# A change to a kernel

A Trainium2 kernel in raw Bass. Each change is traced through the code before it is run; then its result is given, and at the end why.

## The inputs

From the reference program:

~~~python
kernel_name = 'mk_seq_preln_d1_jaxref_r8_d7b363'
_drawn_inputs = setup_inputs
def setup_inputs(seed: int=0):
    np.random.seed(seed)
    _w = jnp.asarray
    def _L0_attn_setup():
        import jax, jax.numpy as jnp
        import numpy as np
        NUM_HEADS = 16
        DIM = 128
        key = jax.random.key(seed)
        kx, kwq, kbq, kwk, kbk = jax.random.split(key, 5)
        B, N, C = (2, 256, DIM)
        s = 1.0 / np.sqrt(C)
        return {'x': jax.random.normal(kx, (B, N, C), dtype=jnp.float32), 'Wq': jax.random.normal(kwq, (C, C), dtype=jnp.float32) * s, 'bq': jax.random.normal(kbq, (C,), dtype=jnp.float32) * 0.01, 'Wk': jax.random.normal(kwk, (C, C), dtype=jnp.float32) * s, 'bk': jax.random.normal(kbk, (C,), dtype=jnp.float32) * 0.01}
    _L0_attn_in = _L0_attn_setup()
    def _L0_ffn_setup():
        import jax, jax.numpy as jnp
        import numpy as np
        D_MODEL = 128
        N_EXPERTS = 8
        TOP_K = 2
        FFN_HIDDEN = 4 * D_MODEL
        key = jax.random.key(seed)
        ks = jax.random.split(key, 6)
        def xavier(k, shape):
            fan_in, fan_out = (shape[-2], shape[-1])
            lim = jnp.sqrt(6.0 / (fan_in + fan_out))
            return jax.random.uniform(k, shape, jnp.float32, -lim, lim)
        x = jax.random.normal(ks[0], (4, 256, D_MODEL), jnp.float32)
        w_gate = xavier(ks[1], (N_EXPERTS, D_MODEL))
        W1 = xavier(ks[2], (N_EXPERTS, D_MODEL, FFN_HIDDEN))
        b1 = jnp.zeros((N_EXPERTS, FFN_HIDDEN), jnp.float32)
        W2 = xavier(ks[3], (N_EXPERTS, FFN_HIDDEN, D_MODEL))
        b2 = jnp.zeros((N_EXPERTS, D_MODEL), jnp.float32)
        return {'x': x, 'w_gate': w_gate, 'W1': W1, 'b1': b1, 'W2': W2, 'b2': b2}
    _L0_ffn_in = _L0_ffn_setup()
    _d = {'L0_attn_x': _L0_attn_in['x'], 'L0_attn_Wq': _L0_attn_in['Wq'], 'L0_attn_bq': _L0_attn_in['bq'], 'L0_attn_Wk': _L0_attn_in['Wk'], 'L0_attn_bk': _L0_attn_in['bk'], 'L0_ffn_w_gate': _L0_ffn_in['w_gate'], 'L0_ffn_W1': _L0_ffn_in['W1'], 'L0_ffn_b1': _L0_ffn_in['b1'], 'L0_ffn_W2': _L0_ffn_in['W2'], 'L0_ffn_b2': _L0_ffn_in['b2']}
    _x0 = _d['L0_attn_x']
    _d['L0_attn_x'] = jax.random.normal(jax.random.fold_in(jax.random.key(seed), 1), (4, 512, 128), dtype=_x0.dtype)
    del _x0
    return _d
def setup_inputs(seed=0):
    import zlib
    import numpy as np
    out = dict(_drawn_inputs(seed))
    spreads = {'L0_ffn_b1': (0.0, 0.1), 'L0_ffn_b2': (0.0, 0.1)}
    factors = {'L0_attn_bq': 37.686, 'L0_attn_bk': 3.684}
    for name, (base, spread) in spreads.items():
        noise = np.random.default_rng([zlib.crc32(name.encode()), seed]).standard_normal(out[name].shape)
        drawn = base * np.exp(spread * noise) if base else spread * noise
        out[name] = jnp.asarray(drawn.astype(out[name].dtype))
    for name, factor in factors.items():
        out[name] = (out[name] * factor).astype(out[name].dtype)
    return out
~~~

## The kernel

This version passes the check below. Parts that the changes do not touch are left out, as marked.

~~~python
from contextlib import ExitStack
import numpy as np
import concourse.bass as bass
from concourse import mybir
ALU = mybir.AluOpType
ACT = mybir.ActivationFunctionType
AX = mybir.AxisListType
F32 = mybir.dt.float32
F16 = mybir.dt.float16
U32 = mybir.dt.uint32
I32 = mybir.dt.int32
P = 128
WSCALE = 64.0
EPS = 1e-5
def preln_attention_moe(nc, x, wq, bq, wk, bk, w_gate, W1, b1, W2, b2, out):
    B, N, C = x.shape
    H, Dh = 16, C // 16
    E, _, F = W1.shape
    T = N // P
    G = H // 4
    HC = F // P
# ... lines 22 to 29 stand in the diff
    with ExitStack() as ctx:
        def sb(name, shape, dt):
            return ctx.enter_context(nc.sbuf_tensor(name, shape, dt))
        def psum(name, shape, dt):
            return ctx.enter_context(nc.psum_tensor(name, shape, dt))
        def sem(name):
            return ctx.enter_context(nc.semaphore(name))
        xs = [nc.dram_tensor(f"xs{b}", [SLOTS_B, 2 * C], F16, kind="Internal").ap() for b in range(B)]
        ys = [nc.dram_tensor(f"ys{b}", [SLOTS_B, C], F32, kind="Internal").ap() for b in range(B)]
        ident = sb("ident", [P, P], F32)
# ... lines 40 to 45 left out
        sel = sb("sel", [P, HC, P], F16)
        two = sb("two", [P, P], F16)
        thr_i = sb("thr_i", [P, E, 4], I32)
        thr = sb("thr", [P, E, 4], F32)
        blk_i = sb("blk_i", [P, NB, E], I32)
        blk = sb("blk", [P, NB, E], F32)
        wqk = sb("wqk", [P, 2 * C], F32)
        bqk = sb("bqk", [P, 2 * C], F32)
        rows = sb("rows", [E, P], F32)
# ... lines 55 to 62 stand in the diff
        ve = sb("ve", [P, 2, T], F32)
        rstd = sb("rstd", [P, 2, T], F32)
        xn = sb("xn", [P, 2, T, C], F32)
        xT = sb("xT", [P, N], F32)
        qkf = sb("qkf", [P, T, 2 * C], F32)
        q_aug = sb("q_aug", [P, T, H, 32], F16)
        k_aug = sb("k_aug", [P, T, H, 32], F16)
# ... lines 70 to 79 left out
        x2f = sb("x2f", [P, N], F32)
# ... lines 81 to 83 left out
        gexp = sb("gexp", [P, T, E], F32)
        gsum = sb("gsum", [P, T], F32)
        grec = sb("grec", [P, T], F32)
        wgt = sb("wgt", [P, B, T, 2], F32)
# ... lines 88 to 97 left out
        pos_f = sb("pos_f", [P, 2, T], F32)
        pos = sb("pos", [P, B, 2, T], U32)
        upto = sb("upto", [P, NB, E], F32)
        exp_f = sb("exp_f", [P, NB], F32)
# ... lines 102 to 115 stand in the diff
        MISC = psum("MISC", [P, N], F32)
        MISC16 = MISC[:, :].bitcast(F16)
        SM16 = [s[:, :].bitcast(F16) for s in SM]
        ST16 = [ST[:, 1, i, :].bitcast(F16) for i in range(2)]
        def q_turned(b):
            return ST16 if b == 0 else SM16
        UP = [ST[:, 0, i, :] for i in range(2)]
# ... lines 123 to 126 left out
        s_wf = [sem("s_w1"), sem("s_w2")]
        s_bst = sem("s_bst")
        s_zero = sem("s_zero")
        s_fill = sem("s_fill")
        s_rowsT = sem("s_rowsT")
        s_cols = sem("s_cols")
        s_grid = sem("s_grid")
        s_wz = sem("s_wz")
# ... lines 135 to 140 stand in the diff
        ln_ve = [sem("ln1_ve"), sem("ln2_ve")]
        ln_rstd = [sem("ln1_rstd"), sem("ln2_rstd")]
        ln_done = [sem("ln1_done"), sem("ln2_done")]
        xT_full = sem("xT_full")
# ... lines 145 to 165 left out
        ot_full = sem("ot_full")
        ot_used = sem("ot_used")
        x1_done = sem("x1_done")
        x2_full = sem("x2_full")
        x2_done = sem("x2_done")
        x2hi_done = sem("x2hi_done")
        x2lo_done = sem("x2lo_done")
        lg_full = sem("lg_full")
# ... lines 174 to 177 left out
        ex_done = sem("ex_done")
        lg_shift = sem("lg_shift")
        gexp_done = sem("gexp_done")
        scat = sem("scat")
        xg_in = [sem(f"xg_in{q}") for q in range(NQ)]
        w_in = [sem(f"w_in{i}") for i in range(RW)]
        xg_full = sem("xg_full")
# ... lines 185 to 192 stand in the diff
        gath = sem("gath")
        res_done = sem("res_done")
        out_dma = sem("out_dma")
        dve_chain = sem("dve_chain")
        pool_chain = sem("pool_chain")
# ... lines 198 to 206 stand in the diff
            rate = 4 if b <= 1 else 3
# ... lines 208 to 237 stand in the diff
        @block.sync
        def _(sp):
            sp.dma_start(xt[:, 0, :, :], x[0].rearrange("(t p) c -> p t c", p=P)).then_inc(x_in, 16)
            sp.dma_start(wqk[:, 0:C], wq).then_inc(s_w, 16)
# ... lines 242 to 250 stand in the diff
                sp.dma_start(bst[r0:r0 + 1, 1, :, :], b2.unsqueeze(0)).then_inc(s_bst, 16)
            sp.wait_ge(s_zero, 1)
            for b in range(B):
                sp.dma_start(xs[b].rearrange("(j p) c -> p j c", p=P), xg[:, :, :]).then_inc(s_fill, 16)
            def spread_k(b):
                if b == 0:
                    sp.wait_ge(s_kTm, 1)
                for n in range(2):
                    sp.wait_ge(kT_done, 2 * b + n + 1)
                    gs = slice(2 * n, 2 * n + 2)
                    for j in range(4):
                        sp.dma_start(kTm[32 * j:32 * j + 32, gs, j, :], kT[32 * j:32 * j + 32, gs, :]).then_inc(km_in[n], 16)
            def load_x(b):
                if b >= 2:
                    sp.wait_ge(x1_done, G * (b - 1))
                sp.dma_start(xt[:, b % 2, :, :], x[b].rearrange("(t p) c -> p t c", p=P)).then_inc(x_in, 16)
            def load_slots(f):
                sp.wait_ge(scat, 16 * 8 * (f + 1))
                if f >= 1:
                    sp.wait_ge(xg_full, NQ * f)
                for q in range(NQ):
                    js = slice(4 * q, min(4 * q + 4, NB))
                    sp.dma_start(xg[:, js, :], xs[f].rearrange("(j p) c -> p j c", p=P)[:, js, :]).then_inc(xg_in[q], 16)
            def fetch_weights(v):
                f, j = v // NB, v % NB
                if v == 0:
                    sp.wait_ge(s_wl, W_CHUNKS)
                    sp.wait_ge(s_bl, 2)
# ... lines 279 to 288 stand in the diff
                js = slice(4 * q, 4 * q + group_len(gq))
                sp.dma_start(ys[f].rearrange("(j p) c -> p j c", p=P)[:, js, :],
                             ysb[:, gq % 2, 0:group_len(gq), :]).then_inc(ys_out[gq % 2], 16)
            def store_out(b):
                sp.wait_ge(res_done, b + 1)
                sp.dma_start(out[b].rearrange("(t p) c -> p t c", p=P), res[:, :, :]).then_inc(out_dma, 16)
# ... lines 295 to 316 left out
            sp.wait_ge(out_dma, 16 * B)
        @block.gpsimd
        def _(pool):
            chain = [0]
            def link(ins):
                chain[0] += 1
                ins.then_inc(pool_chain, 1)
                pool.wait_ge(pool_chain, chain[0])
            def inv_sqrt(b, ln):
                pool.wait_ge(ln_ve[ln], b + 1)
                pool.tensor_tensor(rstd[:, ln, :], ve[:, ln, :], neg_half[:, :], ALU.pow).then_inc(ln_rstd[ln], 1)
            link(pool.memset(ident[:, :], 0.0))
            pool.memset(neg_half[:, :], -0.5).then_inc(s_const, 1)
            pool.affine_select(out=ident[:, :], in_=ident[:, :], compare_op=ALU.not_equal, fill=1.0,
                               base=0, pattern=[[-1, P]], channel_multiplier=1).then_inc(s_const, 1)
            pool.wait_ge(s_const, 2)
            pool.tensor_copy(ident16[:, :], ident[:, :]).then_inc(s_const, 1)
            inv_sqrt(0, 0)
            pool.memset(kTm[:, :, :, :], 0.0).then_inc(s_kTm, 1)
            link(pool.memset(v_aug[:, :, :, :], 0.0))
            pool.memset(v_aug[:, :, :, 8:9], 1.0).then_inc(s_aug_v, 1)
# ... lines 338 to 344 stand in the diff
            link(pool.memset(two[:, :], 0.0))
            pool.affine_select(out=tri[:, :], in_=tri[:, :], compare_op=ALU.is_gt, fill=0.0,
                               base=0, pattern=[[1, P]], channel_multiplier=-1)
# ... lines 348 to 369 stand in the diff
                    pool.wait_ge(pos_done, b + 1)
                    pool.wait_ge(x2lo_done, b + 1)
                    if b == 0:
                        pool.wait_ge(s_fill, 16 * B)
                pool.indirect_dma_start(out=xs[b], out_offset=bass.IndirectOffsetOnAxis(ap=pos[:, b, r, t:t + 1], axis=0),
                                        in_=x2s[:, t, :, :].rearrange("p a c -> p (a c)"), in_offset=None,
                                        bounds_check=SLOTS_B - 1).then_inc(scat, 16)
            def gather(f):
                for par in range(2):
                    pool.wait_ge(ys_out[par], 16 * (NQ // 2) * (f + 1))
                if f >= 1:
                    pool.wait_ge(res_done, f)
                for k in range(2 * T):
                    r, t = k % 2, k // 2
                    pool.indirect_dma_start(out=yg[:, t, r, :], out_offset=None, in_=ys[f],
                                            in_offset=bass.IndirectOffsetOnAxis(ap=pos[:, f, r, t:t + 1], axis=0),
                                            bounds_check=SLOTS_B - 1).then_inc(gath, 16)
            for b in range(B):
                if b >= 2:
                    gather(b - 2)
                if 1 <= b < B - 1:
                    inv_sqrt(b + 1, 0)
# ... lines 392 to 409 stand in the diff
            qv = qkf[:, :, 0:C].rearrange("p t (h d) -> p t h d", d=Dh)
            kv = qkf[:, :, C:2 * C].rearrange("p t (h d) -> p t h d", d=Dh)
            def hi_part(b, n):
                act.wait_ge(qk_done, 2 * (b + 1))
# ... lines 414 to 417 left out
                dst, src = [(k_aug[:, :, :, 0:8], kv), (k_aug[:, :, :, 8:16], kv), (q_aug[:, :, :, 0:8], qv),
                            (q_aug[:, :, :, 16:24], qv), (v_aug[:, :, :, 0:8], kv)][n]
                act.activation(dst, src, ACT.Copy).then_inc(aug_hi, 1)
            def take_kT(b, n):
                act.wait_ge(kT_full, 2 * b + n + 1)
                act.activation(kT[:, 2 * n:2 * n + 2, :].rearrange("p g n -> p (g n)"), SM16[n],
                               ACT.Copy).then_inc(kT_done, 1)
            def take_qr(b, g):
                act.wait_ge(qr_full, G * b + g + 1)
                act.activation(qT1[:, g % 2, :], MISC16[:, 0:N], ACT.Copy).then_inc(qr_done, 1)
# ... lines 428 to 433 left out
            act.activation(cols[:, :], MISC[:, 0:E], ACT.Copy).then_inc(s_cols, 1)
            take_qr(0, 0)
            def take_xg(gq):
                act.wait_ge(xg_full, gq + 1)
                n = group_len(gq)
                act.activation(xgT[:, gq % 2, 0:n, :, :].rearrange("p j a n -> p (j a n)"), MISC16[:, 0:2 * P * n],
# ... lines 440 to 448 stand in the diff
                    act.wait_ge(ys_out[gq % 2], 16 * (gq // 2))
                n = group_len(gq)
                act.activation(ysb[:, gq % 2, 0:n, :].rearrange("p j c -> p (j c)"), Y[gq % 2][:, 0:P * n],
                               ACT.Copy).then_inc(yev_done, 1)
            def gate_exp(b):
                act.wait_ge(lg_shift, b + 1)
                act.activation(gexp[:, :, :], lsh[:, :, :], ACT.Exp).then_inc(gexp_done, 1)
            def take_x2(b):
                act.wait_ge(x2_full, b + 1)
                act.activation(x2f[:, :], MISC[:, :], ACT.Copy).then_inc(x2_done, 1)
                act.wait_ge(ln_done[1], T * (b + 1))
# ... lines 460 to 465 stand in the diff
                for s in range(SLOTS):
                    for pr in range(2):
                        if s < 4 * G:
                            n = PAIRS * b + 2 * s + pr
                            act.wait_ge(st_full, n + 1)
                            if n >= 4:
                                act.wait_ge(av_step, (n - 4) // 2 + 1)
                            act.activation(probs[:, n % 4, :, :], ST[:, n % 2, :, :], ACT.Exp, scale=SCALE).then_inc(exp_done, 1)
# ... lines 474 to 484 stand in the diff
                        take_xg(NQ * (b - 1))
                    if s == 4 * G and nxt:
                        for n in range(2):
                            hi_part(b + 1, n)
                    if s % 4 == 0 and s >= 4:
                        g = s // 4 - 1
                        act.wait_ge(av_step, 4 * (G * b + g + 1))
                        act.activation(avs[:, g % 2, :], AV[:, :], ACT.Copy).then_inc(av_done, 1)
                if nxt:
                    for n in range(2, 5):
# ... lines 495 to 522 stand in the diff
                        if v + 1 == group_first(group_of(v)) + group_len(group_of(v)):
                            take_y(group_of(v))
                for v in todo[steps(b) - LAG - 1:]:
                    if v + 1 == group_first(group_of(v)) + group_len(group_of(v)):
                        take_y(group_of(v))
            gate_exp(B - 1)
        @block.vector
        def _(dve):
            chain = [0]
            def link(ins):
                chain[0] += 1
                ins.then_inc(dve_chain, 1)
                dve.wait_ge(dve_chain, chain[0])
            def ln_moments(ln, src):
                for t in range(T):
                    last = dve.bn_stats(stats[:, ln, t, :], src[:, t, :])
                link(last)
                for t in range(T):
                    last = dve.bn_aggr(mv[:, ln, t, :], stats[:, ln, t, :])
                link(last)
                dve.tensor_scalar(ve[:, ln, :], mv[:, ln, :, 1], EPS, None, ALU.add).then_inc(ln_ve[ln], 1)
            def ln_apply(b, ln, src):
                dve.wait_ge(ln_rstd[ln], b + 1)
                for t in range(T):
                    dve.tensor_scalar(xn[:, ln, t, :], src[:, t, :], mv[:, ln, t, 0:1], rstd[:, ln, t:t + 1],
                                      ALU.subtract, ALU.mult).then_inc(ln_done[ln], 1)
            def add_bias(b, n):
                dve.wait_ge(qk_full, 2 * b + n + 1)
                dve.tensor_tensor(qkf[:, 2 * n:2 * n + 2, :], SM[n][:, :].rearrange("p (t c) -> p t c", t=2),
                                  bqk[:, :].unsqueeze(1).broadcast_to([P, 2, 2 * C]), ALU.add).then_inc(qk_done, 1)
            def lo_part(b, n):
                dve.wait_ge(aug_hi, 5 * b + 2 * n + 1)
                dst, hi, c0 = [(k_aug[:, :, :, 16:24], k_aug[:, :, :, 0:8], C),
                               (q_aug[:, :, :, 8:16], q_aug[:, :, :, 0:8], 0)][n]
                dve.tensor_tensor(dst, qkf[:, :, c0:c0 + C].rearrange("p t (h d) -> p t h d", d=Dh), hi,
                                  ALU.subtract).then_inc(aug_lo, 1)
# ... lines 559 to 569 left out
                                  negate=True).then_inc(sm_max, 2)
            def take_xT(b):
                dve.wait_ge(xT_full, b + 1)
# ... lines 573 to 583 stand in the diff
                for t in range(T):
                    last = dve.max(top[:, t, :], lgs[:, t, :])
                link(last)
                for t in range(T):
                    last = dve.max_index(topi[:, t, :], top[:, t, :], lgs[:, t, :])
                link(last)
            def choose(b):
                link(dve.tensor_copy(topf[:, :, :], topi[:, :, 0:2]))
                for r in range(2):
                    last = dve.tensor_tensor(pickd[:, r, :, :], iota8[:, :].unsqueeze(1).broadcast_to([P, T, E]),
# ... lines 594 to 598 left out
                dve.tensor_tensor(lsh[:, :, :], top[:, :, :], per_tile(top[:, :, 0], E), ALU.subtract).then_inc(lg_shift, 1)
# ... lines 600 to 608 left out
            def place(b):
# ... lines 610 to 612 left out
                for r in range(2):
                    last = dve.tensor_tensor(pos_p[:, r, :, :], pickd[:, r, :, :], pos_e[:, :, :], ALU.mult)
# ... lines 615 to 617 left out
            def name_blocks(b):
                link(dve.tensor_tensor(upto[:, :, :], nblk[:, 3, E:2 * E].unsqueeze(1).broadcast_to([P, NB, E]),
                                       blk[:, :, :], ALU.is_le))
                link(dve.tensor_reduce(exp_f[:, :], upto[:, :, :], AX.X, ALU.add))
                dve.tensor_scalar(exp_i[:, b, 0:NB], exp_f[:, :], float(E - 1), None, ALU.min).then_inc(ex_done, 1)
            def gate_weights(b):
# ... lines 624 to 630 stand in the diff
                if b >= 1:
                    dve.wait_ge(out_dma, 16 * b)
                for t in range(T):
                    last = dve.scalar_tensor_tensor(out=res[:, t, :], in0=yg[:, t, 0, :], scalar=wgt[:, b, t, 0:1],
                                                    in1=x1[:, b, t, :], op0=ALU.mult, op1=ALU.add)
                link(last)
                for t in range(T):
                    last = dve.scalar_tensor_tensor(out=res[:, t, :], in0=yg[:, t, 1, :], scalar=wgt[:, b, t, 1:2],
                                                    in1=res[:, t, :], op0=ALU.mult, op1=ALU.add)
                last.then_inc(res_done, 1)
# ... lines 641 to 661 left out
            for b in range(B):
                nxt = b + 1 < B
                for s in range(SLOTS):
# ... lines 665 to 681 left out
                    for g in range(G):
                        if s == ot_slot(g):
                            dve.wait_ge(ot_full, G * b + g + 1)
# ... lines 685 to 687 left out
                            dve.tensor_tensor(att[:, :, cols_g].rearrange("p t (j d) -> p t j d", d=Dh),
                                              ot[:, :, :, 0:8],
                                              rden[:, g % 2, :, :].unsqueeze(3).broadcast_to([P, T, 4, Dh]),
                                              ALU.mult).then_inc(ot_used, 1)
                            dve.wait_ge(ot_used, G * b + g + 1)
                            dve.tensor_tensor(x1[:, b, :, cols_g], xt[:, b % 2, :, cols_g], att[:, :, cols_g],
                                              ALU.add).then_inc(x1_done, 1)
                dve.wait_ge(x1_done, G * (b + 1))
# ... lines 696 to 701 left out
                if nxt:
                    take_qT(b + 1, 0)
                top_two(b)
# ... lines 705 to 723 stand in the diff
        @block.tensor
        def _(pe):
            def turn_x(b):
                for t in range(T):
                    pe.wait_ge(ln_done[0], T * b + t + 1)
                    last = pe.transpose(SM[0][:, P * t:P * t + P], xn[:, 0, t, :], ident[:, :])
                last.then_inc(xT_full, 1)
# ... lines 731 to 736 left out
            def turn_k(b, n):
                pe.wait_ge(aug_hi, 5 * b + 2)
                pe.wait_ge(aug_lo, 2 * b + 1)
                for g in (2 * n, 2 * n + 1):
                    for t in range(T):
                        last = pe.transpose(SM16[n][:, N * (g % 2) + P * t:N * (g % 2) + P * t + P],
                                            k_aug[:, t, 4 * g:4 * g + 4, :].rearrange("p h r -> p (h r)"), ident16[:, :])
                last.then_inc(kT_full, 1)
            def turn_q(b, n):
                pe.wait_ge(aug_hi, 5 * b + 4)
                pe.wait_ge(aug_lo, 2 * b + 2)
                if b >= 1:
                    pe.wait_ge(kT_done, 2 * b + n + 1)
                for g in (2 * n, 2 * n + 1):
                    for t in range(T):
                        last = pe.transpose(q_turned(b)[n][:, N * (g % 2) + P * t:N * (g % 2) + P * t + P],
                                            q_aug[:, t, 4 * g:4 * g + 4, :].rearrange("p h r -> p (h r)"), ident16[:, :])
                last.then_inc(qT_full, 1)
# ... lines 755 to 776 left out
            def turn_qr(b, g):
                pe.wait_ge(sm_max, SM_N * b + 16 * (g + 1))
                if g >= 2:
                    pe.wait_ge(ot_used, G * b + g - 1)
                if g == 0 and b >= 1:
                    pe.wait_ge(x2_done, b)
                    pe.wait_ge(xg_done, NQ * (b - 1))
                for t in range(T):
                    last = pe.transpose(MISC16[:, P * t:P * t + P],
                                        q_aug[:, t, 4 * g:4 * g + 4, :].rearrange("p h r -> p (h r)"), ident16[:, :])
                last.then_inc(qr_full, 1)
            def score_pair(b, s, pr):
# ... lines 789 to 792 left out
                if s == 0 and b >= 2:
                    if pr == 0:
                        pe.wait_ge(gelu_done, NB * (b - 1))
                    else:
                        pe.wait_ge(yev_done, NQ * (b - 1))
                if c == 0:
                    pe.wait_ge(qr_done, G * b + g + 1)
# ... lines 800 to 803 left out
            def values(b, s):
                g, c = s // 4, s % 4
                if c == 0 and G * b + g >= 1:
                    pe.wait_ge(av_done, G * b + g)
                if s == 0 and b >= 1:
                    pe.wait_ge(pos_done, b)
                for j in range(4):
                    pe.wait_ge(exp_done, PAIRS * b + 2 * s + j // 2 + 1)
                    last = pe.matmul(AV[32 * j:32 * j + 32, :], v_aug[:, c, 4 * g + j, :],
                                     probs[:, (2 * s + j // 2) % 4, j % 2, :], start=(c == 0), stop=(c == T - 1))
                last.then_inc(av_step, 1)
            def turn_out(b, g):
                pe.wait_ge(av_done, G * b + g + 1)
                if g >= 1:
                    pe.wait_ge(ot_used, G * b + g)
                if g + 2 <= G:
                    pe.wait_ge(qr_done, G * b + g + 2)
                if g == G - 1 and b >= 1:
                    pe.wait_ge(xg_done, NQ * (b - 1) + 1)
                for t in range(T):
                    last = pe.transpose(MISC[:, P * t:P * t + P], avs[:, g % 2, P * t:P * t + P], ident[:, :])
                last.then_inc(ot_full, 1)
            def turn_xg(gq):
                q = gq % NQ
                pe.wait_ge(xg_in[q], 16 * (gq // NQ + 1))
                if q >= 1 or gq >= NQ * (B - 1):
                    pe.wait_ge(xg_done, gq)
                for j in range(group_len(gq)):
                    for a in range(2):
# ... lines 833 to 869 stand in the diff
                flat = chosen[:, :, :].rearrange("p t e -> p (t e)")
                pe.matmul(AV[:, 64:64 + T * E], tri[:, :], flat, start=True, stop=False)
                for d in range(1, T):
                    pe.matmul(AV[:, 64 + E * d:64 + E * T], ones[:, :], flat[:, 0:E * (T - d)], start=False, stop=(d == T - 1))
                for t in range(T):
                    last = pe.matmul(AV[:, 128:128 + E], ones[:, :], chosen[:, t, :], start=(t == 0), stop=(t == T - 1))
                last.then_inc(rank_full, 1)
# ... lines 877 to 889 left out
            pe.transpose(MISC[:, 0:E], rows[:, :], ident[0:E, 0:E]).then_inc(s_rowsT, 1)
            for m in range(0, lead(0), 2):
                first_score_max(m)
            pe.wait_ge(s_cols, 1)
            turn_qr(0, 0)
            for b in range(B):
                nxt = b + 1 < B
                for s in range(SLOTS):
# ... lines 898 to 917 left out
                    if b >= 1 and s == 15:
                        pe.wait_ge(ot_used, G * b + G - 1)
# ... lines 920 to 923 left out
                    if 1 <= s <= 4 * G:
# ... lines 925 to 927 left out
                    if nxt and s == 13:
                        turn_x(b + 1)
                    if nxt and s == 14:
# ... lines 931 to 966 stand in the diff
                    for m in sm_of_step(b, i):
                        score_max(b + 1, m)
                    if i >= LAG:
                        for v in todo[i - LAG:i - LAG + 1]:
# ... lines 971 to 986 left out
~~~

## The check

Each version is built for the chip and then run in the instruction-level simulator with its race detector on. The run must end, and the outputs must be finite and agree with the reference within bounds. A version can fail by a data race, a semaphore race, a deadlock, NaN or inf, wrong values, a read of memory that it has not written, or a refusal by the build. The simulator fills memory that was never written with NaN and refuses most reads of bytes that still belong to an earlier tile. The race detector takes semaphore waits and drains, with what follows from them, as order. Queue order serves between TensorE's matmuls and transposes, except in the row-tile case below; on another engine it does not order a compute instruction's write after an earlier compute instruction's read, whatever the distance. It also counts as data races, when nothing orders them, two engines on one PSUM bank and 32-partition quadrant, reads included; two matmuls from different row tiles of one tiling mode into one bank and quadrant; and two Pool instructions in which different Q7 cores both read or both write the same 16 partitions, the cores being counted from each operand's start partition. A wait on an engine's compute instruction covers its earlier compute instructions. Most reads of SBUF or PSUM bytes last written under another tensor's name are refused, padding included.

## Change 1, to the kernel above

~~~diff
--- before.py
+++ after.py
@@ -22,8 +22,8 @@
     NB = 15
     SLOTS_B = NB * P
     NQ = 4
-    RW = 5
-    WB = 4 * F + 2 * P
+    RW = 6
+    WB = 2 * F + P
     HR = 4
     SCALE = float(C) ** -0.5
     assert C == P and Dh == 8 and N == 512
@@ -55,8 +55,11 @@
         cols = sb("cols", [P, E], F32)
         bst = sb("bst", [36, 2, E, P], F32)
         bst16 = sb("bst16", [36, 2, E, P], F16)
-        wf = sb("wf", [P, 2, E * F], F32)
+        w1 = sb("w1", [P, E, F], F32)
+        w2 = sb("w2", [P, E, F], F32)
         wpk = sb("wpk", [P, E, WB], F16)
+        b2p = sb("b2p", [P, E, P], F16)
+        wblk = sb("wblk", [P, RW, WB], F16)
         xt = sb("xt", [P, 2, T, C], F32)
         stats = sb("stats", [P, 2, T, 6], F32)
         mv = sb("mv", [P, 2, T, 2], F32)
@@ -102,14 +105,10 @@
         exp_i = sb("exp_i", [P, B, NB + 1], I32)
         xg = sb("xg", [P, NB, 2 * C], F16)
         xgT = sb("xgT", [P, 2, 4, 2, P], F16)
-        hf = sb("hf", [P, 3, F], F32)
-        hh = sb("hh", [P, HR, HC, P], F16)
-        hl = sb("hl", [P, HR, HC, P], F16)
+        hf = sb("hf", [P, HR, F], F32)
+        ysb = sb("ysb", [P, 2, 4, C], F32)
+        yg = sb("yg", [P, T, 2, C], F32)
         res = sb("res", [P, T, C], F32)
-        wf_flat = wf[:, :, :].rearrange("p a n -> p (a n)")
-        wblk = wf_flat.bitcast(F16)
-        ysb = wf_flat[:, 12 * F:14 * F].rearrange("p (q j c) -> p q j c", q=2, c=C)
-        yg = wf_flat[:, 14 * F:16 * F].rearrange("p (t r c) -> p t r c", t=T, c=C)
         SM = [psum(f"SM{i}", [P, N], F32) for i in range(2)]
         ST = psum("ST", [P, 2, 2, N], F32)
         AV = psum("AV", [P, N], F32)
@@ -135,6 +134,7 @@
         s_wfs = sem("s_wfs")
         s_wh = sem("s_wh")
         s_wl = sem("s_wl")
+        s_b16 = sem("s_b16")
         s_bh = sem("s_bh")
         s_bl = sem("s_bl")
         x_in = sem("x_in")
@@ -185,8 +185,6 @@
         xg_done = sem("xg_done")
         up_full = sem("up_full")
         gelu_done = sem("gelu_done")
-        hh_done = sem("hh_done")
-        hl_done = sem("hl_done")
         down_done = sem("down_done")
         yev_done = sem("yev_done")
         ys_out = [sem("ys_out0"), sem("ys_out1")]
@@ -198,9 +196,11 @@
         SLOTS = 4 * G + 2
         SM_N = 4 * H
         PAIRS = G * 4 * 2
-        LAG = 2
+        LAG = 1
+        SM_FROM = 4
+        X2_AT = 2
         QR = [-1, 3, 7, 11]
-        QR_AT = [8, 11, 11]
+        QR_AT = [12, 11, 11]
         def lead(b):
             return 16 if b <= 1 else 32
         def sm_of_slot(b, s):
@@ -208,30 +208,23 @@
             first_m = lead(b) + rate * s
             return list(range(first_m, min(first_m + rate, SM_N)))
         WARM = 9
-        W_CHUNKS = 2 * E
-        def w_chunk(i):
-            n, e = i // E, i % E
-            return n, e, slice(F * e, F * e + F), slice(2 * F * n, 2 * F * n + F), slice(2 * F * n + F, 2 * F * n + 2 * F)
+        W_CHUNKS = E
         def blocks_after(b):
             return range(0) if b == 0 else range(NB * (b - 1), NB * (b if b < B - 1 else B))
         def steps(b):
-            return max(len(blocks_after(b)) + LAG, 9)
+            return max(len(blocks_after(b)) + LAG, 13)
         def sm_of_step(b, i):
             if b == B - 1:
                 return []
-            return list(range(2 * i, min(2 * i + 2, lead(b + 1))))
+            rate = 2 if b == 0 else 3
+            first_m = rate * (i - SM_FROM)
+            return list(range(first_m, min(first_m + rate, lead(b + 1)))) if i >= SM_FROM else []
         def group_of(v):
             return NQ * (v // NB) + v % NB // 4
         def group_len(gq):
             return 4 if gq % NQ < NQ - 1 else NB - 4 * (NQ - 1)
         def group_first(gq):
             return NB * (gq // NQ) + 4 * (gq % NQ)
-        def scatters_at(b, i):
-            if b == 0:
-                return range(8) if i == 7 else range(0)
-            if b == B - 1:
-                return range(2 * (i - 6), 2 * (i - 6) + 2) if 6 <= i < 10 else range(0)
-            return range(i - 6, i - 5) if 6 <= i < 14 else range(0)
         def ot_slot(g):
             return 4 * g + 6 if g < G - 1 else SLOTS - 1
         block = ctx.enter_context(nc.Block())
@@ -242,9 +235,9 @@
             sp.dma_start(wqk[:, C:2 * C], wk).then_inc(s_w, 16)
             sp.dma_start(bqk[:, 0:C], bq.partition_broadcast(P)).then_inc(s_w, 16)
             sp.dma_start(bqk[:, C:2 * C], bk.partition_broadcast(P)).then_inc(s_w, 16)
-            sp.dma_start(wf[:, 0, :].rearrange("p (e h) -> p e h", e=E), W1.rearrange("e d h -> d e h")).then_inc(s_wf[0], 16)
+            sp.dma_start(w1[:, :, :], W1.rearrange("e d h -> d e h")).then_inc(s_wf[0], 16)
             sp.dma_start(rows[:, :], w_gate).then_inc(s_rows, 16)
-            sp.dma_start(wf[:, 1, :].rearrange("p (e c d) -> p e c d", e=E, c=HC),
+            sp.dma_start(w2[:, :, :].rearrange("p e (c d) -> p e c d", c=HC),
                          W2.rearrange("e (c p) d -> p e c d", p=P)).then_inc(s_wf[1], 16)
             for r0 in (0, 32):
                 sp.dma_start(bst[r0:r0 + HC, 0, :, :], b1.rearrange("e (c h) -> c e h", h=P)).then_inc(s_bst, 16)
@@ -279,10 +272,9 @@
                 if j == 0:
                     sp.wait_ge(ex_done, f + 1)
                 if v >= RW:
-                    sp.wait_ge(down_done, v - RW + 1)
+                    sp.wait_ge(up_full, v - RW + 1)
                 e = sp.value_load(exp_i[0:1, f, j:j + 1], min_val=0, max_val=E - 1)
-                o = WB * (v % RW)
-                sp.dma_start(wblk[:, o:o + WB], wpk[:, bass.ds(e, 1), :].rearrange("p a w -> p (a w)")).then_inc(w_in[v % RW], 16)
+                sp.dma_start(wblk[:, v % RW, :], wpk[:, bass.ds(e, 1), :].rearrange("p a w -> p (a w)")).then_inc(w_in[v % RW], 16)
             def store_slots(gq):
                 f, q = gq // NQ, gq % NQ
                 sp.wait_ge(yev_done, gq + 1)
@@ -338,7 +330,8 @@
             pool.iota(iota8i[:, :], pattern=[[1, E]], base=0, channel_multiplier=0)
             pool.iota(thr_i[:, :, :], pattern=[[0, E], [P, 4]], base=0, channel_multiplier=0)
             pool.iota(blk_i[:, :, :], pattern=[[1, NB], [0, E]], base=0, channel_multiplier=0).then_inc(s_grid, 1)
-            pool.memset(wpk[:, :, 4 * F:WB], 0.0).then_inc(s_wz, 1)
+            pool.memset(wpk[:, :, 2 * F:WB], 0.0).then_inc(s_wz, 1)
+            pool.memset(b2p[:, :, :], 0.0).then_inc(s_wz, 1)
             pool.memset(ones[:, :], 1.0)
             pool.memset(tri[:, :], 1.0)
             pool.memset(sel[:, :, :], 0.0)
@@ -348,22 +341,20 @@
             for r0 in (0, 32):
                 pool.affine_select(out=sel[:, :, :], in_=sel[:, :, :], compare_op=ALU.not_equal, fill=1.0,
                                    base=-r0, pattern=[[-1, HC], [0, P]], channel_multiplier=1)
-                link(pool.affine_select(out=two[:, :], in_=two[:, :], compare_op=ALU.not_equal, fill=1.0,
+                link(pool.affine_select(out=two[:, :], in_=two[:, :], compare_op=ALU.not_equal, fill=1.0 / WSCALE,
                                         base=-r0, pattern=[[0, P]], channel_multiplier=1))
             pool.memset(xg[:, :, :], 0.0).then_inc(s_zero, 1)
             for i in range(W_CHUNKS):
-                n, e, fs, hi, lo = w_chunk(i)
                 pool.wait_ge(s_wh, i + 1)
-                pool.tensor_tensor(wpk[:, e, lo], wf[:, n, fs], wpk[:, e, hi], ALU.subtract).then_inc(s_wl, 1)
-                if i == 10 and B > 1:
-                    inv_sqrt(1, 0)
-            pool.wait_ge(s_bh, 4)
+                pool.tensor_tensor(wpk[:, i, F:2 * F], w1[:, i, :], wpk[:, i, 0:F], ALU.subtract).then_inc(s_wl, 1)
+            pool.wait_ge(s_b16, 2)
             pool.wait_ge(s_wl, W_CHUNKS)
-            pool.tensor_tensor(wpk[32:32 + HC, :, 4 * F:4 * F + P], bst[32:32 + HC, 0, :, :],
+            pool.tensor_tensor(wpk[32:32 + HC, :, 2 * F:WB], bst[32:32 + HC, 0, :, :],
                                bst16[32:32 + HC, 0, :, :], ALU.subtract).then_inc(s_bl, 1)
-            pool.tensor_tensor(wpk[32:33, :, 4 * F + P:WB], bst[32:33, 1, :, :],
-                               bst16[32:33, 1, :, :], ALU.subtract).then_inc(s_bl, 1)
+            pool.tensor_tensor(b2p[32:33, :, :], bst[32:33, 1, :, :], bst16[32:33, 1, :, :], ALU.subtract).then_inc(s_bl, 1)
             pool.wait_ge(s_bl, 2)
+            if B > 1:
+                inv_sqrt(1, 0)
             def scatter(b, k):
                 r, t = k % 2, k // 2
                 if k == 0:
@@ -392,18 +383,9 @@
                 inv_sqrt(b, 1)
                 pool.wait_ge(x2hi_done, b + 1)
                 pool.tensor_tensor(x2s[:, :, 1, :], xn[:, 1, :, :], x2s[:, :, 0, :], ALU.subtract).then_inc(x2lo_done, 1)
-                for i in range(steps(b)):
-                    for v in blocks_after(b)[i:i + 1]:
-                        pool.wait_ge(gelu_done, v + 1)
-                        pool.wait_ge(hh_done, v + 1)
-                        if v >= HR:
-                            pool.wait_ge(down_done, v - HR + 1)
-                        pool.tensor_tensor(hl[:, v % HR, :, :].rearrange("p c n -> p (c n)"), hf[:, v % 3, :],
-                                           hh[:, v % HR, :, :].rearrange("p c n -> p (c n)"), ALU.subtract).then_inc(hl_done, 1)
-                    for k in scatters_at(b, i):
-                        scatter(b, k)
-                    if b == B - 1 and i == NB + 5:
-                        gather(B - 2)
+                for k in range(2 * T):
+                    scatter(b, k)
+            gather(B - 2)
             gather(B - 1)
         @block.scalar
         def _(act):
@@ -440,9 +422,9 @@
                                ACT.Copy).then_inc(xg_done, 1)
             def gelu(v):
                 act.wait_ge(up_full, v + 1)
-                if v >= 3:
-                    act.wait_ge(hl_done, v - 2)
-                act.activation(hf[:, v % 3, :], UP[v % 2], ACT.Gelu, scale=1.0 / WSCALE).then_inc(gelu_done, 1)
+                if v >= HR:
+                    act.wait_ge(down_done, v - HR + 1)
+                act.activation(hf[:, v % HR, :], UP[v % 2], ACT.Gelu, scale=1.0 / WSCALE).then_inc(gelu_done, 1)
             def take_y(gq):
                 act.wait_ge(down_done, group_first(gq) + group_len(gq))
                 if gq >= 2:
@@ -460,6 +442,28 @@
                 if b >= 1:
                     act.wait_ge(scat, 16 * 2 * T * b)
                 act.activation(x2s[:, :, 0, :], xn[:, 1, :, :], ACT.Copy).then_inc(x2hi_done, 1)
+            def split_w1(e):
+                act.wait_ge(s_wf[0], 16)
+                act.activation(w1[:, e, :], w1[:, e, :], ACT.Copy, scale=WSCALE).then_inc(s_wfs, 1)
+                act.wait_ge(s_wfs, e + 1)
+                act.activation(wpk[:, e, 0:F], w1[:, e, :], ACT.Copy).then_inc(s_wh, 1)
+            def split_bias(k):
+                b1_32, b2_32 = slice(32, 32 + HC), slice(32, 33)
+                if k == 0:
+                    act.wait_ge(s_bst, 64)
+                    act.wait_ge(s_wz, 2)
+                    act.activation(wpk[0:HC, :, 2 * F:WB], bst[0:HC, 0, :, :], ACT.Copy, scale=WSCALE).then_inc(s_bh, 1)
+                if k == 1:
+                    act.activation(b2p[0:1, :, :], bst[0:1, 1, :, :], ACT.Copy, scale=WSCALE).then_inc(s_bh, 1)
+                if k == 2:
+                    act.activation(bst[b1_32, 0, :, :], bst[b1_32, 0, :, :], ACT.Copy, scale=WSCALE).then_inc(s_wfs, 1)
+                if k == 3:
+                    act.activation(bst[b2_32, 1, :, :], bst[b2_32, 1, :, :], ACT.Copy, scale=WSCALE).then_inc(s_wfs, 1)
+                if k == 4:
+                    act.wait_ge(s_wfs, W_CHUNKS + 2)
+                    act.activation(bst16[b1_32, 0, :, :], bst[b1_32, 0, :, :], ACT.Copy).then_inc(s_b16, 1)
+                if k == 5:
+                    act.activation(bst16[b2_32, 1, :, :], bst[b2_32, 1, :, :], ACT.Copy).then_inc(s_b16, 1)
             for b in range(B):
                 nxt = b + 1 < B
                 todo = blocks_after(b)
@@ -474,11 +478,9 @@
                         if pr == 0 and s % 4 == 3 and s // 4 + 1 < G:
                             take_qr(b, s // 4 + 1)
                     if b == 0 and s < W_CHUNKS:
-                        n, e, fs, hi, lo = w_chunk(s)
-                        act.wait_ge(s_wf[n], 16)
-                        act.activation(wf[:, n, fs], wf[:, n, fs], ACT.Copy, scale=WSCALE).then_inc(s_wfs, 1)
-                        act.wait_ge(s_wfs, s + 1)
-                        act.activation(wpk[:, e, hi], wf[:, n, fs], ACT.Copy).then_inc(s_wh, 1)
+                        split_w1(s)
+                    if b == 0 and W_CHUNKS <= s < W_CHUNKS + 6:
+                        split_bias(s - W_CHUNKS)
                     if b >= 1 and s == 1:
                         gate_exp(b - 1)
                     if b >= 1 and s == 4 * G:
@@ -495,28 +497,13 @@
                         hi_part(b + 1, n)
                     for n in range(2):
                         take_kT(b + 1, n)
-                if b == 0:
-                    act.wait_ge(s_bst, 64)
-                    act.wait_ge(s_wz, 1)
-                    act.activation(wpk[0:HC, :, 4 * F:4 * F + P], bst[0:HC, 0, :, :], ACT.Copy, scale=WSCALE).then_inc(s_bh, 1)
-                    act.activation(wpk[0:1, :, 4 * F + P:WB], bst[0:1, 1, :, :], ACT.Copy, scale=WSCALE).then_inc(s_bh, 1)
-                    act.activation(bst[32:32 + HC, 0, :, :], bst[32:32 + HC, 0, :, :], ACT.Copy, scale=WSCALE)
-                    act.activation(bst[32:33, 1, :, :], bst[32:33, 1, :, :], ACT.Copy, scale=WSCALE).then_inc(s_wfs, 1)
-                    act.wait_ge(s_wfs, W_CHUNKS + 1)
-                    act.activation(bst16[32:32 + HC, 0, :, :], bst[32:32 + HC, 0, :, :], ACT.Copy).then_inc(s_bh, 1)
-                    act.activation(bst16[32:33, 1, :, :], bst[32:33, 1, :, :], ACT.Copy).then_inc(s_bh, 1)
-                for v in todo[0:1]:
-                    gelu(v)
-                take_x2(b)
-                for v in todo[1:2]:
-                    gelu(v)
                 for i in range(steps(b)):
-                    if i < len(todo):
-                        v = todo[i]
+                    for v in todo[i:i + 1]:
                         if v == group_first(group_of(v)) and v + group_len(group_of(v)) in todo:
                             take_xg(group_of(v) + 1)
-                        if i >= 2:
-                            gelu(v)
+                        gelu(v)
+                    if i == X2_AT:
+                        take_x2(b)
                     if nxt and i == QR_AT[b]:
                         take_qr(b + 1, 0)
                     for v in todo[i - LAG - 1:i - LAG] if i > LAG else []:
@@ -573,11 +560,6 @@
                 dve.tensor_copy(xT[:, :], SM[0][:, :]).then_inc(xT_done, 1)
             def per_tile(a, n):
                 return a.unsqueeze(2).broadcast_to([P, T, n])
-            def hi_hidden(v):
-                dve.wait_ge(gelu_done, v + 1)
-                if v >= HR:
-                    dve.wait_ge(down_done, v - HR + 1)
-                dve.tensor_copy(hh[:, v % HR, :, :].rearrange("p c n -> p (c n)"), hf[:, v % 3, :]).then_inc(hh_done, 1)
             def top_two(b):
                 dve.wait_ge(lg_full, b + 1)
                 link(dve.tensor_copy(lgs[:, :, :], AV[:, 0:T * E].rearrange("p (t e) -> p t e", e=E)))
@@ -624,7 +606,7 @@
                 dve.wait_ge(gexp_done, b + 1)
                 link(dve.tensor_reduce(gsum[:, :], gexp[:, :, :], AX.X, ALU.add))
                 link(dve.reciprocal(grec[:, :], gsum[:, :]))
-                link(dve.scalar_tensor_tensor(out=wgt[:, b, :, :], in0=gexp[:, :, 0:2], scalar=1.0 / WSCALE,
+                link(dve.scalar_tensor_tensor(out=wgt[:, b, :, :], in0=gexp[:, :, 0:2], scalar=1.0,
                                               in1=per_tile(grec[:, :], 2), op0=ALU.mult, op1=ALU.mult))
             def finish(b):
                 dve.wait_ge(gath, 16 * 2 * T * (b + 1))
@@ -705,19 +687,16 @@
                 if nxt:
                     take_qT(b + 1, 1)
                 for i in range(steps(b)):
-                    if i == 1:
+                    if i == X2_AT:
                         choose(b)
-                    if i == 3:
+                    if i == X2_AT + 2:
                         count_blocks(b)
-                    if i == 4:
                         place(b)
-                    if i == 5:
+                    if i == X2_AT + 3:
                         name_blocks(b)
-                    for v in blocks_after(b)[i:i + 1]:
-                        hi_hidden(v)
                     for m in sm_of_step(b, i):
                         row_max(b + 1, m)
-                    if b == B - 1 and i == NB + 9:
+                    if b == B - 1 and i == NB + 12:
                         finish(B - 2)
             gate_weights(B - 1)
             finish(B - 1)
@@ -833,37 +812,42 @@
                         last = pe.transpose(MISC16[:, P * (2 * j + a):P * (2 * j + a) + P],
                                             xg[:, 4 * q + j, P * a:P * a + P], ident16[:, :])
                 last.then_inc(xg_full, 1)
-            def weight(v, o, n):
-                return wblk[:, WB * (v % RW) + o:WB * (v % RW) + o + n]
+            expert = {}
+            def pick_expert(v):
+                f, j = v // NB, v % NB
+                if j == 0:
+                    pe.wait_ge(ex_done, f + 1)
+                expert[v] = pe.value_load(exp_i[0:1, f, j:j + 1], min_val=0, max_val=E - 1)
             def up(v):
                 gq, j = group_of(v), v % NB % 4
                 pe.wait_ge(w_in[v % RW], 16 * (v // RW + 1))
-                if v % NB % 4 == 0:
+                if j == 0:
                     pe.wait_ge(xg_done, gq + 1)
                 if v >= 2:
                     pe.wait_ge(gelu_done, v - 1)
-                dst = UP[v % 2]
-                pe.matmul(dst, weight(v, 4 * F, P), sel[:, :, :].rearrange("p c n -> p (c n)"), start=True, stop=False)
+                dst, wb = UP[v % 2], wblk[:, v % RW, :]
+                pe.matmul(dst, wb[:, 2 * F:WB], sel[:, :, :].rearrange("p c n -> p (c n)"), start=True, stop=False)
                 for c in range(HC):
-                    w1h, w1l = weight(v, P * c, P), weight(v, F + P * c, P)
                     col = dst[:, P * c:P * c + P]
-                    pe.matmul(col, w1h, xgT[:, gq % 2, j, 0, :], start=False, stop=False)
-                    pe.matmul(col, w1h, xgT[:, gq % 2, j, 1, :], start=False, stop=False)
-                    last = pe.matmul(col, w1l, xgT[:, gq % 2, j, 0, :], start=False, stop=(c == HC - 1))
+                    pe.matmul(col, wb[:, P * c:P * c + P], xgT[:, gq % 2, j, 0, :], start=False, stop=False)
+                    pe.matmul(col, wb[:, P * c:P * c + P], xgT[:, gq % 2, j, 1, :], start=False, stop=False)
+                    last = pe.matmul(col, wb[:, F + P * c:F + P * c + P], xgT[:, gq % 2, j, 0, :],
+                                     start=False, stop=(c == HC - 1))
                 last.then_inc(up_full, 1)
             def down(v):
                 gq, j = group_of(v), v % NB % 4
+                if v == 0:
+                    pe.wait_ge(s_wf[1], 16)
                 if j == 0 and gq >= 2:
                     pe.wait_ge(yev_done, gq - 1)
                 dst = Y[gq % 2][:, P * j:P * j + P]
-                pe.matmul(dst, two[:, :], weight(v, 4 * F + P, P), start=True, stop=False)
-                pe.wait_ge(hh_done, v + 1)
+                pe.matmul(dst, two[:, :], b2p[:, bass.ds(expert[v], 1), :].rearrange("p a n -> p (a n)"),
+                          start=True, stop=False)
+                pe.wait_ge(gelu_done, v + 1)
                 for c in range(HC):
-                    pe.matmul(dst, hh[:, v % HR, c, :], weight(v, 2 * F + P * c, P), start=False, stop=False)
-                    pe.matmul(dst, hh[:, v % HR, c, :], weight(v, 3 * F + P * c, P), start=False, stop=False)
-                pe.wait_ge(hl_done, v + 1)
-                for c in range(HC):
-                    last = pe.matmul(dst, hl[:, v % HR, c, :], weight(v, 2 * F + P * c, P), start=False, stop=(c == HC - 1))
+                    last = pe.matmul(dst, hf[:, v % HR, P * c:P * c + P],
+                                     w2[:, bass.ds(expert[v], 1), P * c:P * c + P].rearrange("p a n -> p (a n)"),
+                                     start=False, stop=(c == HC - 1))
                 last.then_inc(down_done, 1)
             def rank_tokens(b):
                 pe.wait_ge(chosen_done, b + 1)
@@ -931,36 +915,36 @@
                         project(b + 1, 0)
                         project(b + 1, 1)
                 todo = blocks_after(b)
-                if nxt:
-                    turn_k(b + 1, 1)
                 pe.wait_ge(exp_done, PAIRS * (b + 1))
-                for v in todo[0:1]:
-                    up(v)
-                if nxt:
-                    turn_q(b + 1, 0)
-                for t in range(T):
-                    pe.wait_ge(ln_done[1], T * b + t + 1)
-                    last = pe.transpose(MISC[:, P * t:P * t + P], xn[:, 1, t, :], ident[:, :])
-                last.then_inc(x2_full, 1)
-                for v in todo[1:2]:
-                    up(v)
-                if nxt:
-                    turn_q(b + 1, 1)
-                pe.wait_ge(x2_done, b + 1)
-                if b == 0:
-                    pe.wait_ge(s_cols, 1)
-                for t in range(T):
-                    last = pe.matmul(AV[:, E * t:E * t + E], x2f[:, P * t:P * t + P], cols[:, :],
-                                     start=True, stop=True)
-                last.then_inc(lg_full, 1)
                 for i in range(steps(b)):
-                    if i < len(todo):
-                        v = todo[i]
+                    for v in todo[i:i + 1]:
+                        pick_expert(v)
+                    if nxt and i == 0:
+                        turn_k(b + 1, 1)
+                    for v in todo[i:i + 1]:
                         if v == group_first(group_of(v)) and v + group_len(group_of(v)) in todo:
                             turn_xg(group_of(v) + 1)
-                        if i >= 2:
-                            up(v)
-                    if i == 2:
+                        up(v)
+                    if nxt and i == 1:
+                        turn_q(b + 1, 0)
+                    if i == X2_AT:
+                        for t in range(T):
+                            pe.wait_ge(ln_done[1], T * b + t + 1)
+                            if b >= 1 and t == 0:
+                                pe.wait_ge(xg_done, NQ * (b - 1) + 2)
+                            last = pe.transpose(MISC[:, P * t:P * t + P], xn[:, 1, t, :], ident[:, :])
+                        last.then_inc(x2_full, 1)
+                        if nxt:
+                            turn_q(b + 1, 1)
+                    if i == X2_AT + 1:
+                        pe.wait_ge(x2_done, b + 1)
+                        if b == 0:
+                            pe.wait_ge(s_cols, 1)
+                        for t in range(T):
+                            last = pe.matmul(AV[:, E * t:E * t + E], x2f[:, P * t:P * t + P], cols[:, :],
+                                             start=True, stop=True)
+                        last.then_inc(lg_full, 1)
+                    if i == X2_AT + 2:
                         rank_tokens(b)
                     if nxt and i == QR_AT[b]:
                         turn_qr(b + 1, 0)
~~~

### Trace

1. The diff in order.
 - Constants: `RW` 5→6; `WB` 2304→1152 fp16 columns.
 - Buffers: `wf` becomes `w1` and `w2` (fp32). New `b2p`, `wblk`, `ysb`, `yg` tensors replace views of `wf`. `hf` gets HR=4 slots; `hh` and `hl` go.
 - Semaphores: `s_b16` added, `hh_done` and `hl_done` removed, one more `w_in`.
 - Schedule: `LAG` 1, `SM_FROM` 4, `X2_AT` 2, `QR_AT` [12,11,11], `W_CHUNKS` 8, new `steps` and `sm_of_step`.
 - SP: loads `w1`/`w2`; a slot is refilled after `up_full`.
 - Pool: second memset, `two` filled with 1/WSCALE, w1-only split, scatters in one run, `inv_sqrt(1, 0)` later.
 - ACT: `gelu` into four slots, `split_w1`, `split_bias`, `take_x2` at step 2.
 - DVE: no `hi_hidden`; `wgt` loses 1/WSCALE; later steps.
 - PE: `pick_expert`, fp32 `down`, x2 transposes, logits and ranks at steps 2, 3, 4.

2. Space per partition. `w1`+`w2` = 32768 B, the same as `wf`. `wpk` falls by 18432; `b2p` +2048, `wblk` +13824, `hf` +2048, `hh`/`hl` −8192, `ysb`+`yg` +8192. The net is −512 B. Semaphores: two go, two come.

3. Is the weight preparation ordered? ACT at b=0, s=0..7 scales `w1[:, e, :]` in place, waits `s_wfs >= e+1`, and copies to `wpk[:, e, 0:F]` with `s_wh`. Pool waits `s_wh >= i+1` before the subtraction into `F:2*F`. At s=8 `split_bias(0)` waits `s_bst` 64 (four DMAs) and `s_wz` 2 (both memsets). k=2 and k=3 raise `s_wfs` to 10, the value k=4 waits for. k=4 and k=5 raise `s_b16` to 2. Pool waits for that, then writes rows 32.. of `wpk` and `b2p`. ACT's hi rows precede the `s_b16` increments on its queue, so that wait covers them.

4. Do Pool's Q7 cores clash on partition 32? The memset reaches it with core 2, and the subtraction starting at 32 with core 0; the Trainium skill says consecutive Pool instructions do not synchronise the cores. Here `s_wz` → ACT → `s_b16` → Pool closes it for both tensors. The chunk subtractions are covered by `s_wl >= W_CHUNKS`.

5. Values. `b2p` holds 64·b2 as hi row 0 and lo row 32; `two` is 1/64 in those rows, exact in fp16, so the bias product is b2. `w2` is unscaled, `Gelu` takes 1/64, and `wgt` drops 1/64. `UP` column block c is hidden chunk c by token; `w2[p, e, (c d)]` is W2[e, c·128+p, d]. The sum over c is right, with both operands of each of those matmuls fp32. The fp16 bias matmul opens the same fp32 group with `start=True`; earlier j columns in the bank are already closed, and clearing bits keeps their data.

6. Who orders PE's reads of `b2p`, `w2` and `exp_i`? SP waits `s_wl` 8 and `s_bl` 2 before fetch 0; `up(0)` waits `w_in[0]`, so `b2p` is written before `down(0)`. `w2` is covered by `pe.wait_ge(s_wf[1], 16)`. `pick_expert` waits `ex_done` f+1 at j=0. For f=3 (v=45, step 15 of b=3) DVE gives it at step 5. The dynamic slices are in range by `min_val`/`max_val`. `expert` holds all 60 values in Python; how the builder assigns their registers is not shown, though SP already makes 60 such loads.

7. Rings. `wblk` slot v%6 is read only by `up`, so `up_full >= v-5` frees it. `w_in[0]`: v=0 needs 16, v=6 needs 32, each issued after the earlier reader. `hf` v=4 waits `down_done` 1; the down matmuls wait `gelu_done` v+1. `UP[v % 2]` waits `gelu_done` v-1. All close.

8. Does `xgT` lose a reader's wait? At v=4 ACT runs `take_xg(2)` into half 0, last read by `up(3)`; ACT has already run `gelu(3)`, which waited `up_full` 4. At v=42, `take_xg(12)` follows `gelu(41)`. Ordered.

9. MISC. At step 0 PE transposes group 4(b-1)+1 into it; at step 2 the x2 transposes wait `xg_done` NQ(b-1)+2, which covers it. Step 3 waits `x2_done`, so `turn_xg` at step 4 is clear of ACT's x2 read. `turn_qr(b+1, 0)` waits `xg_done` NQ·b, and group 3's turn is at step 8, before 11. At b=0 `ln_done[1]` follows DVE's last MISC read.

10. AV and ST. Logits go in at step 3, after ACT took AV. Ranks at step 4 wait `chosen_done`, behind `top_two`'s copy of AV on DVE. `exp_done` PAIRS(b+1) now precedes `turn_k` and every `up`; ACT's exponentials do not need that `turn_k`.

11. Do the engines block each other after the slots? ACT's `take_kT(b+1, 1)` needs `turn_k`, which PE issues at step 0 before `up`. DVE takes `qT` 0, then logits from step 3, then `qT` 1 turned at step 2. DVE `choose` precedes PE's rank. Score maxima start at step 4: b=0 covers 16 by step 11 and the qr turn is at 12; b=1 has 21 by step 10, needs 16 at step 11, and reaches 32 by step 14.

12. Downs. At step i PE runs `down(todo[i-1])`; b=1 has 16 steps, ending with v=14. ACT's `take_y` looks at todo[i-2] and the tail todo[14:]. `down(8)` at step 9 needs `yev_done` 1, taken at ACT step 5. For b=3, 31 steps reach v=59, and DVE's `finish(2)` at i=27 follows `down(44)` at step 15.

13. Pool. The scatters of b=3 need step 4 products only; `turn_xg(12)` at step 12 waits for the slots loaded afterwards. `gather(2)` comes next, then `gather(3)`. `yg` reuse keeps `res_done` f.

14. Can the later `inv_sqrt(1, 0)` lock up b=0? It now needs ACT's s=13, formerly s=10. That needs scores of slot 13 and `av_step` 12; PE's `turn_x(1)` comes at s=13. The row maxima end at slot 11 and `take_qr(0, 3)` is at ACT s=11. A cycle arises only if DVE applies the norm before those maxima; its slot is in left-out lines, as are SP's schedule and the start of PE's slots.

15. The riskiest new access is PE's read of `b2p` by a register index, closed by `pe.wait_ge(w_in[v % RW], 16 * (v // RW + 1))` behind SP's `s_bl` wait. No printed line yields a fault; the residual risks are a lock in slots 11 to 13 and PE's registers. The forecast is a pass.

Verdict before the run: it passes the check (chance of passing: 79 in 100).

### Result

The version failed with a data race.

~~~text
PsumBankConflict: PSUM bank conflict (core 0): PE WRITE(MISC) and the earlier DVE READ(MISC) both use PSUM bank 7, partitions 0-31, and nothing orders them: the earlier instruction is DVE instruction #250 and engine PE is only synchronized with DVE instructions through #249.
Prior Instruction I-2779 : DVE Reciprocal wait:S[ot_full]>=8 out=[dt.float32@rden_set+16:[[32, 128], [1, 16]]] in=[dt.float32@MISC_set+8:[[512, 128], [32, 16]]]  update:S[dve_chain]++1
Current Instruction I-4420 :  PE Matmult wait:S[xg_done]>=1 out=[dt.float16@MISC_set:[[1024, 128], [1, 128]]] in=[dt.float16@ident16_set:[[128, 128], [1, 128]], dt.float16@xg_set+1024:[[3840, 128], [1, 128]]] start_tensor_calc=True stop_tensor_calc=True is_transpose=True tile_size=(128, 128) tile_position=(0, 0) 
~~~

## Trying a fix

PE's write of MISC waits `xg_done` 1 and reads `xg` from column 1024, slot 4: this is `turn_xg(1)` at step 0 of b=1. DVE's reciprocal waits `ot_full` 8, so it reads `turn_out(1, 3)` from MISC. The `xg_done` wait orders PE after ACT's copy of group 0, not after that DVE read. Before the change the x2 transposes preceded this call, and their `ln_done[1]` waits, behind DVE's last attention work, covered it; moving them to `X2_AT` exposed `turn_xg`. Trace step 9 missed this reader. PE needs a wait for `ot_used` G*(b+1), raised by the multiplication after the reciprocal. It belongs directly before the call, after `turn_k`. The x2 transposes keep `ln_done[1]`, and group 0's turn is printed behind an `ot_used` wait.

~~~diff
--- before.py
+++ after.py
@@ -924,4 +924,5 @@
                     for v in todo[i:i + 1]:
                         if v == group_first(group_of(v)) and v + group_len(group_of(v)) in todo:
+                            pe.wait_ge(ot_used, G * (b + 1))
                             turn_xg(group_of(v) + 1)
                         up(v)
~~~

At b=1 the wait asks for 8, the count DVE reaches on the instruction after the reciprocal, so every read of the turned output is ordered before the transposes. `turn_out(b, 3)` is already issued, so DVE can reach that count, and `turn_k` still precedes the wait. Later calls of the same batch meet a satisfied wait. The remaining risk is a second fault behind the first, in SP's left-out schedule or the register loads; a pass is likelier. Chance of passing: 80 in 100.

The patched version passed the check.

The run confirms that the added wait removes the reported conflict and that the patched version passes the check; it was not run on a chip. It cures the fault: PE holds `turn_xg(1)`, and `up(0)` behind it, until DVE releases group 3. That `turn_out(b, 3)` is already issued, and that DVE can reach the count, rests on slot lines that are left out; the passing run bears both out. "group 0's turn is printed behind" guesses: only that `ot_used` wait is printed, the call left out.

## Why change 1 failed

Two engines on one PSUM bank and 32-partition quadrant must be ordered, reads included, and the wait for `xg_done` 1, raised by ACT, does not cover this DVE read. The `ot_used` wait printed at slot 15 reaches only `G * b + G - 1`, group 2's release; group 3's is one higher. In the kernel before, the `ln_done[1]` waits ahead of the step loop supplied the missing order.

The fault could spoil results on a chip too: the Trainium skill's PSUM page says hardware does not arbitrate such collisions, and the transpose could also overwrite attention output not yet read.

The trace in hindsight. Step 9 went wrong. It notes "At step 0 PE transposes group 4(b-1)+1 into it", then checks, of that transpose, only that the later x2 transposes wait for ACT's copy of it. For b >= 1 it never asks who read `MISC` before step 0. "At b=0 `ln_done[1]` follows DVE's last MISC read" names the protecting wait, but b=0 has no blocks and so no `turn_xg` in its step loop; for b >= 1 that wait came at step 2, after the write.

The removed lines of the PE hunk showed the `ln_done[1]` wait that used to stand before the step loop.

Step 15's "No printed line yields a fault" falls with step 9. Step 1 is wrong about `b2p`, without effect on the result: `b2p` takes over columns of `wpk`, and only `wblk`, `ysb` and `yg` were views of `wf`.

To carry over. When a block holding a wait is moved later on one queue, check every access that now runs ahead of it against the accesses, on other engines or its own, that the wait used to order, at the least these: between two engines in PSUM any access to the same bank and 32-partition quadrant, reads included, and otherwise any access to the same bytes where one of the two writes. Do so in each batch where the access occurs.
